# A change to a kernel

A Trainium2 kernel in raw Bass. Each change is traced through the code before it is run; then its result is given, and at the end why.

## The inputs

From the reference program:

~~~python
kernel_name = 'mk_gps_d1_gnn_r32_85af66'
~~~

The reference program's inputs, by name, type and shape:

~~~text
x: float32 [3125, 256]
src: int32 [50000]
dst: int32 [50000]
L0_gnn_W1: float32 [256, 128]
L0_gnn_b1: float32 [128]
L0_gnn_W2: float32 [128, 256]
L0_gnn_b2: float32 [256]
L0_mix_t: float32 [4]
L0_mix_w_qkv: float32 [256, 384]
L0_mix_mem_kv: float32 [2, 4, 32, 4]
L0_mix_w_out: float32 [128, 256]
L0_mix_b_out: float32 [256]
L0_mix_g_out: float32 [256]
L0_mix_g_pre: float32 [256]
L0_ffn_router_w: float32 [8, 256]
L0_ffn_w1: float32 [8, 256, 256]
L0_ffn_b1: float32 [8, 256]
L0_ffn_w2: float32 [8, 256, 256]
L0_ffn_b2: float32 [8, 256]
~~~

## The kernel

This version passes the check below. Parts that the changes do not touch are left out, as marked.

~~~python
from contextlib import ExitStack
import concourse.bass as bass
from concourse import mybir
ALU = mybir.AluOpType
ACT = mybir.ActivationFunctionType
AX = mybir.AxisListType
F32 = mybir.dt.float32
BF16 = mybir.dt.bfloat16
F16 = mybir.dt.float16
F32R = mybir.dt.float32r
I32 = mybir.dt.int32
P = 128
NODES, DIM, HID, EDGES = 3125, 256, 128, 50000
HEADS, HEAD_DIM, MEM = 4, 32, 4
EXPERTS = 8
W = 5
PT = 125
C = 5
SLOTS = C * W
WINDOWS = NODES // W
EDGE_TILES = -(-EDGES // P)
TCH = -(-EDGE_TILES // P)
TLAST = EDGE_TILES - (TCH - 1) * P
STEPS = 1024
CH = STEPS // P
KEYS = SLOTS * W
NO_NODE = 4000
NO_KEY = 1000.0
UNIT = 8
GROUP = 4
UNITS = P // UNIT
PAIR = 2
BUFFERS = 3
SPILLED = CH - BUFFERS
SECOND_ORDER = [*range(SPILLED, CH), *range(SPILLED)]
QKV = 3 * HID
assert EDGE_TILES + WINDOWS - 1 <= STEPS and SLOTS * PT == NODES
TILE_GROUPS = [(n, min(4, SLOTS - n)) for n in range(0, SLOTS, 4)]
class Steps:
    def __init__(self, eng, sem):
        self.eng, self.sem, self.n, self.base = eng, sem, 0, 0
    def did(self, ins):
        ins.then_inc(self.sem, 1)
        self.n += 1
    def wait(self):
        self.eng.wait_ge(self.sem, self.base + self.n)
    def enter(self, i, per):
        self.start, self.per, self.base = self.n, per, i * per
    def leave(self, count):
        assert self.n - self.start == self.per, (self.n - self.start, self.per)
        self.n, self.base = self.start + count * self.per, 0
def gps_layer(nc, x, src, dst, gnn_w1, gnn_b1, gnn_w2, gnn_b2, w_qkv, mem_kv, w_out, b_out, g_out,
              g_pre, router_w, moe_w1, moe_b1, moe_w2, moe_b2, out):
    ctx = ExitStack()
    with ctx:
        def sb(name, shape, dt, scope=ctx):
            return scope.enter_context(nc.sbuf_tensor(name, shape, dt))
        def sem(name):
            return ctx.enter_context(nc.semaphore(name))
        psA, psB, psC, psD = (ctx.enter_context(nc.psum_tensor(f"ps{n}", [P, 1024], F32)) for n in "ABCD")
# ... lines 61 to 74 left out
        scale = sb("scale", [P, 2], F32)
# ... lines 76 to 86 left out
        eb1 = sb("eb1", [P, 2 * EXPERTS], F32)
        comb = sb("comb", [P, SLOTS, EXPERTS], F32)
        SUMS_BYTES = (2 * CH * W * HID * 2 + W * HID * 4 + W * P * 4)
        COUNTS_BYTES = KEYS * P * 2
        HOT_BYTES = 2 * UNIT * (P + KEYS) * 2
        HS2_BYTES = SLOTS * 2 * HID * 2
        COUNTS_AT = SUMS_BYTES + HS2_BYTES + HOT_BYTES
        with ExitStack() as st:
            used = 0
            def early(name, shape, dt):
                nonlocal used
                size = {F32: 4, I32: 4, F16: 2, BF16: 2}[dt]
                for n in shape[1:]:
                    size *= n
                used += size
                return sb(name, shape, dt, st)
            def up_to(offset, name):
                nonlocal used
                assert used <= offset, (name, used, offset)
                if used < offset:
                    sb(f"before_{name}", [P, (offset - used) // 2], F16, st)
                used = offset
# ... lines 109 to 136 left out
            ctx_m = early("ctx_m", [P, P], F32)
            ctxT = early("ctxT", [P, P], F32)
            wmix = early("wmix", [P, DIM], F32)
            zinv = early("zinv", [P, 1], F32)
            wout = early("wout", [P, DIM], F32)
            qT = early("qT", [P, 2, 4 * PT], F32)
            up_to(SUMS_BYTES, "hs2")
            src_slot = early("src_slot", [P, TCH, P], F32)
            q_r = early("q_r", [P, TCH, P], F16)
            q_wt = early("q_wt", [P, TCH, P], F16)
            q_b = early("q_b", [P, TCH, P], F16)
            q_key = early("q_key", [P, TCH, P], F16)
            outside = early("outside", [P, STEPS], BF16)
            r_in = early("r_in", [P, STEPS], BF16)
            iota_s = early("iota_s", [P, STEPS], F16)
            tile_at = early("tile_at", [P, TCH, STEPS], F16)
            up_to(COUNTS_AT, "counts")
            e_dst = early("e_dst", [P, TCH, P], I32)
            e_src = early("e_src", [P, TCH, P], I32)
            dst_w = early("dst_w", [P, TCH, P], I32)
            src_w = early("src_w", [P, TCH, P], I32)
            src_c = early("src_c", [P, TCH, P], I32)
            src_d = early("src_d", [P, TCH, P], F32)
            past = early("past", [P, TCH, STEPS], F16)
            r_hot = early("r_hot", [P, W, STEPS], BF16)
            up_to(COUNTS_AT + COUNTS_BYTES, "second_counts")
            xn = early("xn", [P, SLOTS, DIM], F32)
            up_to(COUNTS_AT + 2 * COUNTS_BYTES, "qkv")
            qkv = early("qkv", [P, SLOTS, QKV + 1], F32)
            gout_all = early("gout_all", [P, DIM], F32)
            mix = qkv[:, :, HID:QKV]
        with ExitStack() as st:
            part2 = sb("part2", [P, 2, CH, W * HID], F16, st)
            post = sb("post", [P, W * HID], F32, st)
            aggT = sb("aggT", [P, W, P], F32, st)
            experts_from = st.pop_all()
            hs2 = sb("hs2", [P, SLOTS, 2, HID], F16, st)
            hot_b = sb("hot_b", [P, 2, UNIT // PAIR, P, PAIR], BF16, st)
            hot_k = sb("hot_k", [P, 2, UNIT // PAIR, KEYS, PAIR], BF16, st)
            counts = sb("counts", [P, BUFFERS, P, KEYS], F16, st)
            counts5 = counts[:, :, :, :].rearrange("p r s (a d) -> p r a d s", d=W)
        kept = nc.dram_tensor("kept_counts", [SPILLED, P, P * KEYS], F16).ap()
        with ExitStack() as st:
            w_hi = sb("w_hi", [P, 2, EXPERTS, 2, DIM], F32R, st)
            with ExitStack() as raw:
                w_raw = sb("w_raw", [P, 2, EXPERTS, 2, DIM], F32, raw)
# ... lines 183 to 247 left out
        acc_mixed = sem("acc_mixed")
        acc_xn_ok = sem("acc_xn_ok")
        hot_ready = sem("hot_ready")
        built = sem("built")
        counts_ok = sem("counts_ok")
        summed = sem("summed")
        sums_high_ok = sem("sums_high_ok")
        sums_low_ok = sem("sums_low_ok")
        tok_ok = sem("tok_ok")
        tok_added = sem("tok_added")
        token_high_ok = sem("token_high_ok")
        token_full_ok = sem("token_full_ok")
        token_low_ok = sem("token_low_ok")
# ... lines 261 to 285 left out
        hs_low_ok = sem("hs_low_ok")
# ... lines 287 to 298 left out
        HALVES = ((0, 312, 0), (311, 314, 1))
        assert HALVES[1][0] + HALVES[1][1] == W * PT
        def out_place(f, d):
            bank = (3 * f + d // 2) % 4
            at = 512 * (bank % 2) + DIM * (d % 2)
            return (psC, psD)[bank // 2][0:PT, at:at + DIM]
        TOKEN_PARTS = ((0, 0, W, psA[:, 0:W * P]), (1, 0, 3, psA[:, W * P:8 * P]), (1, 3, W, psC[:, 512:512 + 2 * P]))
        x_v = x.rearrange("(c p m) f -> p c (m f)", p=PT, m=W)
        acc_v = acc[:, :, :].rearrange("p (c m) f -> p c (m f)", m=W)
        @block.sync
        def _(sp):
            full = (TCH - 1) * P
            n_last = EDGES // P - full
            tail = EDGES - (EDGES // P) * P
            sp.wait_ge(pads, 4)
            for e_sb, e in ((e_dst, dst), (e_src, src)):
                sp.dma_start(e_sb[:, 0:TCH - 1, :], e[0:full * P].rearrange("(c p e) -> p c e", p=P, e=P)).then_inc(in_edges, 16)
                sp.dma_start(e_sb[0:n_last, TCH - 1, :], e[full * P:(full + n_last) * P].rearrange("(p e) -> p e", e=P)).then_inc(in_edges, 16)
                sp.dma_start(e_sb[n_last:n_last + 1, TCH - 1, 0:tail], e[(full + n_last) * P:EDGES].rearrange("(p e) -> p e", p=1)).then_inc(in_edges, 16)
            ends = dst[0:(EDGES // P) * P].rearrange("(t e) -> t e", e=P)[:, P - 1:P]
            sp.dma_start(prev_dst[1:P, 0:1], ends[0:P - 1, :], allow_slow_non_contiguous=True).then_inc(in_edges, 16)
            for c in range(1, TCH):
                k = P if c < TCH - 1 else TLAST
                sp.dma_start(prev_dst[0:k, c:c + 1], ends[c * P - 1:c * P - 1 + k, :],
                             allow_slow_non_contiguous=True).then_inc(in_edges, 16)
            for lo, hi in ((0, 112), (112, PT)):
                sp.dma_start(acc_v[lo:hi], x_v[lo:hi]).then_inc(in_x, 16)
            loads = [
                (wcat[:, :, 0:HID], gnn_w1.rearrange("(k p) f -> p k f", p=P)),
                (wcat[:, :, HID:HID + QKV], w_qkv.rearrange("(k p) f -> p k f", p=P)),
                (mem_k[:, :], mem_kv[0].rearrange("h d m -> (h d) m")),
                (mem_v[:, :], mem_kv[1].rearrange("h d m -> (h d) m")),
                (wout[:, :], w_out),
                (w2g[:, :], gnn_w2),
                (b1_all[:, :], gnn_b1.rearrange("(a f) -> a f", a=1).to_broadcast([P, HID])),
                (b2_all[:, :], gnn_b2.rearrange("(a f) -> a f", a=1).to_broadcast([P, DIM])),
                (bout_all[:, :], b_out.rearrange("(a f) -> a f", a=1).to_broadcast([P, DIM])),
                (gout_all[:, :], g_out.rearrange("(a f) -> a f", a=1).to_broadcast([P, DIM])),
                (gpre[:, 0:1], g_pre[0:P].rearrange("(p a) -> p a", a=1)),
                (gpre[:, 1:2], g_pre[P:DIM].rearrange("(p a) -> p a", a=1)),
                (rw_nat[:, :], router_w),
                (eb2_raw[0:EXPERTS, :], moe_b2),
                (eb2_raw[32:32 + EXPERTS, :], moe_b2),
                (eb2_raw[64:64 + EXPERTS, :], moe_b2),
                (eb1_nat[:, :], moe_b1.rearrange("e (h p) -> (e h) p", p=P)),
            ]
            for to, frm in loads:
                sp.dma_start(to, frm).then_inc(in_w, 16)
            assert len(loads) == 17
            for k in range(SPILLED):
                sp.wait_ge(counts_ok, UNITS * (k + 1))
                sp.dma_start(kept[k], counts[:, k % BUFFERS].rearrange("p s j -> p (s j)")).then_inc(kept_ok[k], 16)
            for k in range(SPILLED):
                sp.wait_ge(kept_ok[k], 16)
                sp.wait_ge(summed, CH + k + 1)
                sp.dma_start(counts[:, (SPILLED + k) % BUFFERS].rearrange("p s j -> p (s j)"),
                             kept[k]).then_inc(back_ok[k], 16)
            sp.wait_ge(summed, 2 * CH)
            for i, w, loaded in ((0, moe_w1, in_w1), (1, moe_w2, in_w2)):
                sp.dma_start(w_raw[:, i, :, :, :].rearrange("p e k f -> p (e k) f"), w.rearrange("e (k p) f -> p (e k) f", p=P)).then_inc(loaded, 16)
            out_v = out.rearrange("(c p m) f -> p c (m f)", p=PT, m=W)
            for c in range(C):
                sp.wait_ge(weighted, 4 + 3 * EXPERTS * (c + 1))
                for lo, hi in ((0, 112), (112, PT)):
                    sp.dma_start(out_v[lo:hi, c], acc_v[lo:hi, c]).then_inc(stored, 16)
            sp.wait_ge(stored, 32 * C)
        IN_W = 16 * 17
        IN_EDGES = 16 * 10
        @block.gpsimd
        def _(pool):
            pool.memset(e_dst[:, TCH - 1, :], NO_NODE).then_inc(pads, 1)
            pool.memset(e_src[:, TCH - 1, :], 0).then_inc(pads, 1)
            pool.memset(prev_dst[:, :], 0).then_inc(pads, 1)
            pool.memset(eb2_raw[:, :], 0).then_inc(pads, 1)
            kw = dict(allow_small_or_imprecise_dtypes=True)
            pool.iota(t_of[:, :], [[P, TCH]], base=0, channel_multiplier=1, **kw).then_inc(consts, 1)
            pool.iota(iota_s[:, :], [[1, STEPS]], base=0, channel_multiplier=0, **kw).then_inc(consts, 1)
            pool.iota(t_of16[:, :], [[P, TCH]], base=0, channel_multiplier=1, **kw).then_inc(consts, 1)
            pool.iota(s_of[:, :], [[P, CH]], base=0, channel_multiplier=1, **kw).then_inc(consts, 1)
            pool.iota(ident_row[:, :], [[1, P]], base=0, channel_multiplier=0, **kw).then_inc(consts, 1)
            pool.iota(ident_col[:, :], [[0, 1]], base=0, channel_multiplier=1, **kw).then_inc(consts, 1)
            pool.iota(iota_j[:, :, :], [[1, P], [0, PAIR]], base=0, channel_multiplier=0, **kw).then_inc(consts, 1)
            pool.memset(ones16[:, :], 1.0).then_inc(consts, 1)
            pool.memset(ones_row[:, :], 1.0).then_inc(consts, 1)
            for n, i in enumerate((1, 0)):
                if n:
                    pool.wait_ge(merged, 2 * C)
                    pool.memset(comb3[:], 0.0).then_inc(comb3_clear, 1)
                pool.wait_ge(w_hi_ok, n + 1)
                pool.tensor_tensor(w_lo[:, i], w_raw[:, i], w_hi[:, i].bitcast(F32), ALU.subtract).then_inc(w_lo_ok, 1)
        CONSTS = 9
        FIRST = 9
        assert FIRST + P // UNIT == SLOTS
        @block.vector
        def _(v):
# ... lines 394 to 471 left out
            def hot_unit(slot, column):
                cols = bass.ds(column, UNIT)
                for hot, n, val in ((hot_b, P, brow), (hot_k, KEYS, key)):
                    pairs = UNIT // PAIR
                    v.tensor_tensor(hot[:, slot], iota_j[:, 0:n, :].unsqueeze(1).to_broadcast([P, pairs, n, PAIR]),
                                    val[:, cols].rearrange("p (g s) -> p g s", g=pairs).unsqueeze(2).to_broadcast([P, pairs, n, PAIR]),
                                    ALU.is_equal).then_inc(hot_ready, 1)
            qv = qkv[0:PT, :, 0:HID].rearrange("p n (h d) -> p n h d", h=HEADS)
            qr = qred[0:PT, :].rearrange("p (n h) -> p n h", h=HEADS)
            def q_block(c):
                sl = slice(W * c, W * c + W)
                return qv[:, sl], qr[:, sl], qr[:, sl].unsqueeze(3).to_broadcast([PT, W, HEADS, HEAD_DIM])
            def q_softmax_end(c):
                q, r, rb = q_block(c)
                v.wait_ge(q_exp, c + 1)
                st.did(v.tensor_reduce(r, q, AX.X, ALU.add))
                st.wait()
                st.did(v.reciprocal(r, r))
                st.wait()
                v.tensor_tensor(q, q, rb, ALU.mult).then_inc(q_done, 1)
            def block_done(c):
                q, r, rb = q_block(c)
                v.wait_ge(projected_qkv_ok, W * c + W)
                h = hs[0:PT, W * c:W * c + W, :]
                v.tensor_tensor(h, h, dinv[0:PT, W * c:W * c + W].unsqueeze(2).to_broadcast([PT, W, HID]), ALU.mult).then_inc(hs_ok, 1)
                st.did(v.tensor_reduce(r, q, AX.X, ALU.max))
                st.wait()
                v.tensor_tensor(q, q, rb, ALU.subtract).then_inc(q_sub, 1)
                st.did(v.tensor_reduce(kmax_of[0:PT, c, :], qkv[0:PT, W * c:W * c + W, HID:2 * HID].rearrange("p n f -> p f n"), AX.X, ALU.max))
                v.wait_ge(hs_ok, c + 1)
                st.did(v.tensor_reduce(hs_max[0:PT, c + 1:c + 2], h.rearrange("p d f -> p (d f)"), AX.X, ALU.max, apply_absolute_value=True))
            def add_xn(c):
                a = acc[0:PT, W * c:W * c + W, :]
                v.tensor_tensor(a, a, xn[0:PT, W * c:W * c + W, :], ALU.add).then_inc(xn_free, 1)
            def add_b2(c):
                a = acc[0:PT, W * c:W * c + W, :]
                v.wait_ge(xn_free, c + 1)
                v.tensor_tensor(a, a, b2_all[0:PT, :].unsqueeze(1).to_broadcast([PT, W, DIM]), ALU.add).then_inc(acc_xn_ok, 1)
            def add_mix(c):
                m = mix[0:PT, W * c:W * c + W, :]
                for n in range(W * c, W * c + W):
                    ins = v.scalar_tensor_tensor(mix[0:PT, n, :], mix[0:PT, n, :], mnorm[0:PT, n:n + 1], gout_all[0:PT, :], ALU.mult, ALU.mult)
                    ins.then_inc(mix_scaled, 1)
                v.wait_ge(acc_xn_ok, c + 1)
                v.wait_ge(mix_scaled, W * c + W)
                a = acc[0:PT, W * c:W * c + W, :]
                v.tensor_tensor(a, a, m, ALU.add).then_inc(acc_mixed, 1)
# ... lines 519 to 569 left out
            def hs_low(c, n):
                v.wait_ge(hs_high_ok, n + 1)
                v.scalar_tensor_tensor(hs2[0:PT, bass.ds(W * c, W), 1, :], hs[0:PT, bass.ds(W * c, W), :], scale[0:PT, 0:1],
                                       hs2[0:PT, bass.ds(W * c, W), 0, :], ALU.mult, ALU.subtract).then_inc(hs_low_ok, 1)
# ... lines 574 to 599 left out
            v.wait_ge(attention_pe, 4)
            v.tensor_copy(ctxT[:], psB[:, 0:P]).then_inc(attention_dve, 1)
            v.wait_ge(router_in, 1)
            v.tensor_copy(wr[:], psD[:, 0:2 * EXPERTS].rearrange("p (k e) -> p k e", k=2)).then_inc(router_ok, 1)
# ... lines 604 to 607 left out
            v.wait_ge(attention_pe, 5)
            v.tensor_copy(wmix[:], psB[:, 256:256 + DIM]).then_inc(attention_dve, 1)
            for g, (n0, tiles) in enumerate(TILE_GROUPS):
                v.wait_ge(attended, g + 1)
# ... lines 612 to 619 left out
            v.nop().then_inc(second_ok, 2)
            v.wait_ge(norm_ok, 1)
            for c in range(C):
                add_mix(c)
            v.wait_ge(projected_h_ok, SLOTS)
            st.wait()
            def sums_low(place, chunk, nth):
                v.wait_ge(sums_high_ok, nth + 1)
                v.scalar_tensor_tensor(part2[:, 1, chunk, :], (psB, psC)[place % 2][:, 0:W * HID], 1.0 / P, part2[:, 0, chunk, :],
                                       ALU.mult, ALU.subtract).then_inc(sums_low_ok, 1)
            for layer in range(2):
                if layer == 0:
                    for k in range(CH):
                        for unit in range(UNITS * (k + 1) + 2, min(UNITS * (k + 2) + 2, UNITS * CH)):
                            v.wait_ge(built, 2 * unit - 2)
                            hot_unit(unit % 2, UNIT * unit)
                        sums_low(k, k, k)
                else:
                    for i, k in enumerate(SECOND_ORDER):
                        sums_low(i, k, CH + i)
                post_v = post[0:PT, :].rearrange("p (d f) -> p d f", d=W)
                if layer == 0:
                    for c in range(C):
                        v.wait_ge(hs_ok, c + (C + 1))
                        dv = dinv[0:PT, W * c:W * c + W].unsqueeze(2).to_broadcast([PT, W, HID])
                        v.wait_ge(merged, c + 1)
# ... lines 646 to 651 left out
                        st.wait()
                        v.scalar_tensor_tensor(hs[0:PT, bass.ds(W * c, W), :], post_v, 0.0, dv, ALU.max, ALU.mult).then_inc(hs_ok, 1)
                        v.wait_ge(hs_ok, c + (C + 2))
                        st.did(v.tensor_reduce(hs_max[0:PT, bass.ds(c + 1, 1)], hs[0:PT, bass.ds(W * c, W), :].rearrange("p d f -> p (d f)"),
# ... lines 656 to 661 left out
            def token_low(c):
                v.wait_ge(token_high_ok, c + 1)
                cols = slice(W * PT * c, W * PT * (c + 1))
                v.tensor_tensor(tokT_lo[:, :, cols], tokT[:], tokT_hi[:, :, cols].bitcast(F32), ALU.subtract).then_inc(token_low_ok, 1)
# ... lines 666 to 744 left out
            def add_bias2(g, n0, tiles):
                v.wait_ge(bias2_in, g + 1)
                a = acc[0:PT, bass.ds(n0, tiles), :]
                v.tensor_tensor(a, a, (psC, psD)[g % 2][0:PT, 0:DIM * tiles].rearrange("p (t f) -> p t f", f=DIM), ALU.add).then_inc(bias2_ok, 1)
# ... lines 749 to 752 left out
            def take(base, c, f):
                v.wait_ge(down, base + (f + 3))
                v.wait_ge(weighted, 3 * base + (3 * f + 4))
                for d in range(W):
                    a = acc[0:PT, bass.ds(W * c + d, 1), :].rearrange("p a f -> p (a f)")
                    cw = comb[0:PT, bass.ds(W * c + d, 1), f:f + 1].rearrange("p a e -> p (a e)")
                    y = v.scalar_tensor_tensor(a, out_place(f, d), cw, a, ALU.mult, ALU.add)
                    if d % 2 or d == W - 1:
                        y.then_inc(weighted, 1)
# ... lines 762 to 774 left out
        def _(pe):
# ... lines 776 to 804 left out
            def transposes(n):
                pe.wait_ge(xn_ok, n + 1)
                if n >= 2:
                    pe.wait_ge(xn_transposed_ok, n - 1)
                for k in range(2):
                    m = pe.transpose(psB[:, 512 * (n % 2) + P * k:512 * (n % 2) + P * k + PT], xn[0:PT, n, P * k:P * k + P], ident[0:PT, 0:PT])
                m.then_inc(xn_transposed, 1)
            def project(n):
                if n == 0:
                    pe.wait_ge(wcat_ok, 2)
                pe.wait_ge(xn_transposed_ok, n + 1)
                if n >= 2:
                    pe.wait_ge(projected_h_ok, n - 1)
                    pe.wait_ge(projected_qkv_ok, n - 1)
                for k in range(2):
                    m = pe.matmul(psC[0:PT, 512 * (n % 2):512 * (n % 2) + 512], xnT[:, n % 2, k, :], wcat[:, k, :], start=(k == 0), stop=(k == 1))
                m.then_inc(projected, 1)
            def build(g, j, slot, ps):
                if j % 2 == 0:
                    pe.wait_ge(hot_ready, g + 2)
                    if g >= 4:
                        pe.wait_ge(counts_ok, g // 2 - 1)
                bank = 512 * (j % 2)
                for q in range(GROUP):
                    m = pe.matmul(ps[:, bank + KEYS * q:bank + KEYS * q + KEYS], hot_b[:, slot, (GROUP * (j % 2) + q) // PAIR, :, q % PAIR],
                                  hot_k[:, slot, (GROUP * (j % 2) + q) // PAIR, :, q % PAIR],
                                  start=True, stop=True)
                m.then_inc(built, 1)
# ... lines 833 to 843 left out
            def spread_scale(layer):
                pe.wait_ge(max_ok, layer + 1)
                pe.transpose(psD[0:1, 768:768 + PT], hs_max[0:PT, 0:1], ident[0:PT, 0:PT]).then_inc(max_in, 1)
                pe.wait_ge(pow_ok, layer + 1)
                pe.matmul(psD[:, 896:898], ones_row[:, :], top_hs[:, 2:4], start=True, stop=True).then_inc(pow_in, 1)
            pe.wait_ge(attention_dve, 1)
            pe.wait_ge(counts_ok, UNITS)
            pe.transpose(psA[:, 0:PT], kmax[0:PT, :], ident[0:PT, 0:PT]).then_inc(attention_pe, 1)
            pe.wait_ge(attention_dve, 3)
            pe.wait_ge(projected_qkv_ok, SLOTS)
            pe.transpose(psB[0:MEM, 0:P], mem_k[:], ident[:, :])
            pe.transpose(psB[0:MEM, 256:256 + P], mem_v[:], ident[:, :])
            pe.matmul(psA[:, 256:256 + P], kmax_mat[:], ident[:, :], start=True, stop=True).then_inc(attention_pe, 1)
            spread_scale(0)
            pe.wait_ge(attention_dve, 9)
# ... lines 859 to 862 left out
            pe.wait_ge(k_exp, C + 1)
            pe.matmul(psB[:, 512:512 + P + 1], memkT[:], memvT[:], start=False, stop=True).then_inc(attention_pe, 1)
            pe.wait_ge(attention_dve, 13)
            pe.transpose(psB[:, 0:P], ctx_m[:], ident[:, :]).then_inc(attention_pe, 1)
            pe.wait_ge(attention_dve, 14)
            pe.matmul(psB[:, 256:256 + DIM], ctxT[:], wout[:], start=True, stop=True).then_inc(attention_pe, 1)
            pe.wait_ge(q_done, C)
            def q_transposes(g):
                if g >= 2:
                    pe.wait_ge(q_transposed_ok, g - 1)
                n0, tiles = TILE_GROUPS[g]
                for t in range(tiles):
                    m = pe.transpose(psD[:, 512 * (g % 2) + PT * t:512 * (g % 2) + PT * t + PT], qkv[0:PT, n0 + t, 0:HID], ident[0:PT, 0:PT])
                m.then_inc(q_transposed, 1)
# ... lines 877 to 886 left out
                pe.wait_ge(q_transposed_ok, g + 1)
                if g >= 2:
                    pe.wait_ge(attended_ok, g - 1)
                for t in range(tiles):
                    m = pe.matmul((psC, psB)[g % 2][0:PT, DIM * t:DIM * t + DIM], qT[:, g % 2, PT * t:PT * t + PT], wmix[:], start=True, stop=True)
                m.then_inc(attended, 1)
            def add_slot(buf, par, a, start):
                ca = counts5[0:PT, buf, a, :, :]
                ha = hs2[0:PT, a, :, :]
                for d in range(W):
                    for part in range(2):
                        m = pe.matmul((psB, psC)[par][:, HID * d:HID * d + HID], ca[:, d, :], ha[:, part, :],
                                      start=start and part == 0 and d % 4 == 0, stop=part == 1, skip_group_check=True)
                return m
            def merge(c, used, ps=psD):
                pe.wait_ge(merge_used, used)
                for lo, hi in ((0, 512), (512, W * HID)):
                    for k in range(CH):
                        for part in range(2):
                            m = pe.matmul(ps[0:PT, lo:hi], sel[:, k, bass.ds(PT * c, PT)], part2[:, part, k, lo:hi],
                                          start=(k == 0 and part == 0), stop=(k == CH - 1 and part == 1))
                m.then_inc(merged, 1)
            pe.nop().then_inc(down, 2)
            pe.wait_ge(consts, 9)
            pe.nop().then_inc(second_in, 1)
            pe.wait_ge(attended_ok, len(TILE_GROUPS))
            for layer in range(2):
                if layer == 0:
                    for k in range(CH):
                        pe.wait_ge(counts_ok, UNITS * (k + 1))
                        if k >= 2:
                            pe.wait_ge(sums_low_ok, k - 1)
                        pe.wait_ge(hs_low_ok, 1)
                        add_slot(k % BUFFERS, k % 2, 0, True)
                        due = 1
                        for j in range(2 * UNITS if k < CH - 1 else 0):
                            g = 2 * UNITS * (k + 1) + j
                            build(g, j, j // 2 % 2, (psA, psD)[j // 2 % 2])
                            while 2 * UNITS * due < (SLOTS - 3) * (j + 1):
                                if k == 0 and due % W == 0:
                                    pe.wait_ge(hs_low_ok, due // W + 1)
                                add_slot(k % BUFFERS, k % 2, due, False)
                                due += 1
                        for a in range(due, SLOTS):
                            m = add_slot(k % BUFFERS, k % 2, a, False)
                        m.then_inc(summed, 1)
                    pe.wait_ge(sums_low_ok, CH)
                    pe.wait_ge(counts_ok, UNITS * CH)
                    for c in range(C):
                        merge(c, max(c, 1), (psD, psA)[c % 2])
                else:
                    spread_scale(layer)
                    for i, k in enumerate(SECOND_ORDER):
                        if i >= BUFFERS:
                            pe.wait_ge(back_ok[k], 16)
                        pe.wait_ge(sums_low_ok, CH + i - 1)
                        for a in range(SLOTS):
                            if i == 0 and a % W == 0:
                                pe.wait_ge(hs_low_ok, C + a // W + 1)
                            m = add_slot((SPILLED + i) % BUFFERS, i % 2, a, a == 0)
                        m.then_inc(summed, 1)
                    pe.wait_ge(sums_low_ok, 2 * CH - 1)
            def merge_transposed(c):
                if c:
                    pe.wait_ge(second_sums_ok, 2 * c)
                for d in range(W):
                    o = psD[:, PT * d:PT * d + PT] if d < 4 else psD[:, 512:512 + PT]
                    for part in range(2):
                        pe.matmul(o, hs2[0:PT, W * c + d, part, :], diag[0:PT, 0:PT], start=part == 0, stop=False)
                    for k in SECOND_ORDER:
                        if k == SECOND_ORDER[-1] and c == 0 and d == 0:
                            pe.wait_ge(sums_low_ok, 2 * CH)
                        for part in range(2):
                            m = pe.matmul(o, part2[:, part, k, HID * d:HID * d + HID], sel[:, k, PT * c:PT * c + PT],
                                          start=False, stop=(k == SECOND_ORDER[-1] and part == 1))
                m.then_inc(merged, 1)
            def times_w2(c):
                pe.wait_ge(second_sums_ok, 2 * c + 2)
                pe.wait_ge(second_ok, 2 * c + 2)
                for d in range(W):
                    o = psB[0:PT, DIM * d:DIM * d + DIM] if d < 4 else psC[0:PT, 0:DIM]
                    m = pe.matmul(o, aggT[:, d, 0:PT], w2g[:], start=True, stop=True)
                m.then_inc(second_in, 1)
            def token_transposes(c):
                pe.wait_ge(tok_ok, c + 1)
                pe.wait_ge(token_full_ok, 3 * c + 3)
                for j in range(2 * W):
                    o = psA[:, P * j:P * j + PT] if j < 8 else psC[:, 512 + P * (j - 8):512 + P * (j - 8) + PT]
                    m = pe.transpose(o, tok[0:PT, j % W, P * (j // W):P * (j // W) + P], ident[0:PT, 0:PT])
                m.then_inc(tok_transposed, 1)
            THREE = ((0, 0), (0, 1), (1, 0))
            def logits(c):
                pe.wait_ge(token_full_ok, 3 * c + 6)
                for d in range(W):
                    out_cols = psC[0:PT, bass.ds(768 + EXPERTS * W * c + EXPERTS * d, EXPERTS)]
                    for k in range(2):
                        m = pe.matmul(out_cols, tokT[:, k, PT * d:PT * d + PT], wr[:, k, :], start=(k == 0), stop=(k == 1))
                m.then_inc(logit_in, 1)
# ... lines 985 to 996 left out
            def comb_transposes(g, tiles):
                if g == 0:
                    pe.wait_ge(comb3_ok, 1)
                if g >= 2:
                    pe.wait_ge(comb_transposed_ok, g - 1)
                for t in range(tiles):
                    m = pe.transpose(psA[0:96, 512 * (g % 2) + PT * t:512 * (g % 2) + PT * t + PT], comb3[0:PT, 4 * g + t, :], ident[0:PT, 0:PT])
                m.then_inc(comb_transposed, 1)
            def bias2(g, tiles):
                pe.wait_ge(comb_transposed_ok, g + 1)
                if g >= 2:
                    pe.wait_ge(bias2_ok, g - 1)
                for t in range(tiles):
                    m = pe.matmul((psC, psD)[g % 2][0:PT, DIM * t:DIM * t + DIM], combT[:, g % 2, PT * t:PT * t + PT], eb2[:], start=True, stop=True)
                m.then_inc(bias2_in, 1)
# ... lines 1012 to 1016 left out
            def up(E, c, e):
                for h in range(2):
                    pe.wait_ge(hidden_ok, 2 * E + (h + 3))
                    for n, (at, size, _) in enumerate(HALVES):
                        for i, (a, b) in enumerate(THREE):
                            for k in range(2):
                                m = pe.matmul((psA, psB)[h][:, 512 * n:512 * n + size], (w_hi, w_lo)[a][:, 0, e, k, P * h:P * h + P],
                                              (tokT_hi, tokT_lo)[b][:, k, bass.ds(W * PT * c + at, size)],
                                              start=(i == 0 and k == 0), stop=(i == 2 and k == 1))
                    m.then_inc(upped, 1)
# ... lines 1027 to 1046 left out
        def _(act):
# ... lines 1048 to 1053 left out
            def xn_copy(n):
                act.wait_ge(xn_transposed, n + 1)
                if n >= 2:
                    act.wait_ge(projected, n - 1)
                act.copy(xnT[:, n % 2, :, :], psB[:, 512 * (n % 2):512 * (n % 2) + 256].rearrange("p (k q) -> p k q", k=2)[:, :, 0:PT]).then_inc(xn_transposed_ok, 1)
            def q_exponential(c):
                act.wait_ge(q_sub, c + 1)
                act.activation(qkv[0:PT, W * c:W * c + W, 0:HID], qkv[0:PT, W * c:W * c + W, 0:HID], ACT.Exp).then_inc(q_exp, 1)
            def take_counts(unit):
                k, u = unit // UNITS, unit % UNITS
                if u == 0 and k == 2:
                    act.wait_ge(acc_mixed, C)
                if u == 0 and k >= BUFFERS:
                    act.wait_ge(summed, k - BUFFERS + 1)
                    act.wait_ge(kept_ok[k - BUFFERS], 16)
                act.wait_ge(built, 2 * unit + 2)
                act.copy(counts[:, k % BUFFERS, UNIT * u:UNIT * u + UNIT, :].rearrange("p (h s) j -> p h (s j)", h=2),
                         (psA, psD)[unit % 2][:, :].rearrange("p (h x) -> p h x", h=2)[:, :, 0:GROUP * KEYS]).then_inc(counts_ok, 1)
            xn_copy(0)
            for n in range(SLOTS):
                if n + 1 < SLOTS:
                    xn_copy(n + 1)
                act.wait_ge(projected, n + 1)
                act.copy(hs[0:PT, n, :], psC[0:PT, 512 * (n % 2):512 * (n % 2) + HID]).then_inc(projected_h_ok, 1)
                act.activation(qkv[0:PT, n, 0:QKV], psC[0:PT, 512 * (n % 2) + HID:512 * (n % 2) + 512], ACT.Copy,
                               scale=xnorm[0:PT, n:n + 1]).then_inc(projected_qkv_ok, 1)
                if n == FIRST - 4:
                    act.wait_ge(degree_ok, 1)
# ... lines 1082 to 1093 left out
            def hs_high(layer):
                act.wait_ge(scale_ok, layer + 1)
                with act.Fori(0, C) as c:
                    act.activation(hs2[0:PT, bass.ds(W * c, W), 0, :], hs[0:PT, bass.ds(W * c, W), :], ACT.Copy, scale=scale[0:PT, 0:1]).then_inc(hs_high_ok, 1)
            hs_high(0)
            def squares(g):
                act.wait_ge(attended_ok, g + 1)
                for n in range(4 * g, min(4 * g + 4, SLOTS)):
                    sa.did(act.activation(xn[0:PT, n, :], mix[0:PT, n, :], ACT.Square, accum_out=small[0:PT, 2, n:n + 1]))
            act.wait_ge(xn_free, C)
            for g, (n0, tiles) in enumerate(TILE_GROUPS):
                act.wait_ge(q_transposed, g + 1)
                if g >= 2:
                    act.wait_ge(attended, g - 1)
                act.copy(qT[:, g % 2, 0:PT * tiles], psD[:, 512 * (g % 2):512 * (g % 2) + PT * tiles]).then_inc(q_transposed_ok, 1)
                if g >= 2:
                    squares(g - 2)
# ... lines 1111 to 1113 left out
            act.activation(small[0:PT, 3, :], small[0:PT, 2, :], ACT.Sqrt).then_inc(attended_norm_ok, 1)
            act.nop().then_inc(hidden_ok, 4)
            act.nop().then_inc(token_full_ok, 3)
            act.preload_act_table(ACT.Copy)
            act.wait_ge(acc_xn_ok, C)
            for layer in range(2):
                def sums_high(place, chunk, nth):
                    act.wait_ge(summed, nth + 1)
                    act.activation(part2[:, 0, chunk, :], (psB, psC)[place % 2][:, 0:W * HID], ACT.Copy, scale=1.0 / P).then_inc(sums_high_ok, 1)
                if layer == 0:
                    for k in range(CH):
                        for unit in range(UNITS * (k + 1), min(UNITS * (k + 2), UNITS * CH)):
                            take_counts(unit)
                        sums_high(k, k, k)
                    hs_high(1)
                else:
                    act.wait_ge(merged, C)
                    for i, k in enumerate(SECOND_ORDER):
                        sums_high(i, k, CH + i)
            def agg_copy(c):
                act.wait_ge(merged, C + c + 1)
                act.wait_ge(second_in, c + 1)
                act.copy(aggT[:, 0:4, 0:PT], psD[:, 0:4 * PT].rearrange("p (d q) -> p d q", d=4)).then_inc(second_sums_ok, 1)
                act.copy(aggT[:, 4, 0:PT], psD[:, 512:512 + PT]).then_inc(second_sums_ok, 1)
            def std(c):
                act.wait_ge(var_ok, c + 2)
                act.activation(small[0:PT, 3, 0:W], small[0:PT, 2, 0:W], ACT.Sqrt).then_inc(std_ok, 1)
            def token_high(c):
                act.wait_ge(tok_transposed, c + 1)
                if c:
                    act.wait_ge(logit_in, c)
                    act.wait_ge(token_low_ok, c)
                for k, d0, d1, ps in TOKEN_PARTS:
                    act.copy(tokT[:, k, PT * d0:PT * d1].rearrange("p (d q) -> p d q", q=PT),
                             ps.rearrange("p (d q) -> p d q", q=P)[:, :, 0:PT]).then_inc(token_full_ok, 1)
                act.wait_ge(token_full_ok, 3 * c + 6)
                act.copy(tokT_hi[:, :, W * PT * c:W * PT * (c + 1)], tokT[:]).then_inc(token_high_ok, 1)
            def weights_high(i):
                act.wait_ge((in_w1, in_w2)[i], 16)
                act.copy(w_hi[:, i], w_raw[:, i]).then_inc(w_hi_ok, 1)
            agg_copy(0)
            for c in range(C):
# ... lines 1156 to 1168 left out
            for g in range(7):
                size = PT * (4 if g < 6 else 1)
                act.wait_ge(comb_transposed, g + 1)
                if g >= 2:
                    act.wait_ge(bias2_in, g - 1)
                act.copy(combT[:, g % 2, 0:size], psA[0:96, 512 * (g % 2):512 * (g % 2) + size]).then_inc(comb_transposed_ok, 1)
            act.preload_act_table(ACT.Gelu)
            act.wait_ge(router_ok, 2)
# ... lines 1177 to 1190 left out
_INS = ['x', 'src', 'dst', 'L0_gnn_W1', 'L0_gnn_b1', 'L0_gnn_W2', 'L0_gnn_b2', 'L0_mix_w_qkv', 'L0_mix_mem_kv', 'L0_mix_w_out',
        'L0_mix_b_out', 'L0_mix_g_out', 'L0_mix_g_pre', 'L0_ffn_router_w', 'L0_ffn_w1', 'L0_ffn_b1', 'L0_ffn_w2', 'L0_ffn_b2']
_OUTS = [((NODES, DIM), 'float32')]
def kernel(**inputs):
# ... lines 1195 to 1200 left out
    for name in _INS:
        a = _np.ascontiguousarray(inputs[name])
        arrays[f"in_{name}_dram"] = a
        args.append(nc.dram_tensor(f"in_{name}_dram", a.shape, _mybir.dt.from_np(a.dtype), kind="ExternalInput").ap())
    for i, (shape, dtype) in enumerate(_OUTS):
        dt = _mybir.dt.from_np(_np.dtype(dtype))
        args.append(nc.dram_tensor(f"out_{i}_dram", shape, dt, kind="ExternalOutput").ap())
# ... lines 1208 to 1212 left out
~~~

## The check

Each version is built for the chip and then run in the instruction-level simulator with its race detector on. The run must end, and the outputs must be finite and agree with the reference within bounds. A version can fail by a data race, a semaphore race, a deadlock, NaN or inf, wrong values, a read of memory that it has not written, or a refusal by the build. The simulator fills memory that was never written with NaN and refuses most reads of bytes that still belong to an earlier tile.

## Change 1, to the kernel above

~~~diff
--- before.py
+++ after.py
@@ -33,6 +33,8 @@
 BUFFERS = 3
 SPILLED = CH - BUFFERS
 SECOND_ORDER = [*range(SPILLED, CH), *range(SPILLED)]
+SUM_GROUPS = ((0, 1), (2, 3), (4,))
+SG = len(SUM_GROUPS)
 QKV = 3 * HID
 assert EDGE_TILES + WINDOWS - 1 <= STEPS and SLOTS * PT == NODES
 TILE_GROUPS = [(n, min(4, SLOTS - n)) for n in range(0, SLOTS, 4)]
@@ -90,7 +92,7 @@
         COUNTS_BYTES = KEYS * P * 2
         HOT_BYTES = 2 * UNIT * (P + KEYS) * 2
         HS2_BYTES = SLOTS * 2 * HID * 2
-        COUNTS_AT = SUMS_BYTES + HS2_BYTES + HOT_BYTES
+        COUNTS_AT = SUMS_BYTES + HS2_BYTES + HOT_BYTES + 2 * 2 * HID * 4
         with ExitStack() as st:
             used = 0
             def early(name, shape, dt):
@@ -149,6 +151,7 @@
             outside = early("outside", [P, STEPS], BF16)
             r_in = early("r_in", [P, STEPS], BF16)
             iota_s = early("iota_s", [P, STEPS], F16)
+            gout_all = early("gout_all", [P, DIM], F32)
             tile_at = early("tile_at", [P, TCH, STEPS], F16)
             up_to(COUNTS_AT, "counts")
             e_dst = early("e_dst", [P, TCH, P], I32)
@@ -163,7 +166,6 @@
             xn = early("xn", [P, SLOTS, DIM], F32)
             up_to(COUNTS_AT + 2 * COUNTS_BYTES, "qkv")
             qkv = early("qkv", [P, SLOTS, QKV + 1], F32)
-            gout_all = early("gout_all", [P, DIM], F32)
             mix = qkv[:, :, HID:QKV]
         with ExitStack() as st:
             part2 = sb("part2", [P, 2, CH, W * HID], F16, st)
@@ -173,6 +175,7 @@
             hs2 = sb("hs2", [P, SLOTS, 2, HID], F16, st)
             hot_b = sb("hot_b", [P, 2, UNIT // PAIR, P, PAIR], BF16, st)
             hot_k = sb("hot_k", [P, 2, UNIT // PAIR, KEYS, PAIR], BF16, st)
+            sum_both = sb("sum_both", [P, 2, 2 * HID], F32, st)
             counts = sb("counts", [P, BUFFERS, P, KEYS], F16, st)
             counts5 = counts[:, :, :, :].rearrange("p r s (a d) -> p r a d s", d=W)
         kept = nc.dram_tensor("kept_counts", [SPILLED, P, P * KEYS], F16).ap()
@@ -251,6 +254,8 @@
         built = sem("built")
         counts_ok = sem("counts_ok")
         summed = sem("summed")
+        sums_out = sem("sums_out")
+        sums_added = sem("sums_added")
         sums_high_ok = sem("sums_high_ok")
         sums_low_ok = sem("sums_low_ok")
         tok_ok = sem("tok_ok")
@@ -305,6 +310,14 @@
         TOKEN_PARTS = ((0, 0, W, psA[:, 0:W * P]), (1, 0, 3, psA[:, W * P:8 * P]), (1, 3, W, psC[:, 512:512 + 2 * P]))
         x_v = x.rearrange("(c p m) f -> p c (m f)", p=PT, m=W)
         acc_v = acc[:, :, :].rearrange("p (c m) f -> p c (m f)", m=W)
+        def sum_bank(g, d):
+            return (psB[:, 0:512], psB[:, 512:1024], psC[:, 0:512])[g][:, 2 * HID * (d % 2):2 * HID * (d % 2) + 2 * HID]
+        def sum_part(part, k, g):
+            return part2[:, part, k, 2 * HID * g:2 * HID * g + HID * len(SUM_GROUPS[g])]
+        def sum_parts(g):
+            return (psB[:, 0:512], psB[:, 512:1024], psC[:, 0:2 * HID])[g].rearrange("p (d q f) -> p d q f", q=2, f=HID)
+        def sum_place(k, g):
+            return sum_both[:, (SG * k + g) % 2, 0:HID * len(SUM_GROUPS[g])]
         @block.sync
         def _(sp):
             full = (TCH - 1) * P
@@ -350,10 +363,10 @@
                 sp.dma_start(kept[k], counts[:, k % BUFFERS].rearrange("p s j -> p (s j)")).then_inc(kept_ok[k], 16)
             for k in range(SPILLED):
                 sp.wait_ge(kept_ok[k], 16)
-                sp.wait_ge(summed, CH + k + 1)
+                sp.wait_ge(summed, SG * (CH + k + 1))
                 sp.dma_start(counts[:, (SPILLED + k) % BUFFERS].rearrange("p s j -> p (s j)"),
                              kept[k]).then_inc(back_ok[k], 16)
-            sp.wait_ge(summed, 2 * CH)
+            sp.wait_ge(summed, SG * 2 * CH)
             for i, w, loaded in ((0, moe_w1, in_w1), (1, moe_w2, in_w2)):
                 sp.dma_start(w_raw[:, i, :, :, :].rearrange("p e k f -> p (e k) f"), w.rearrange("e (k p) f -> p (e k) f", p=P)).then_inc(loaded, 16)
             out_v = out.rearrange("(c p m) f -> p c (m f)", p=PT, m=W)
@@ -623,20 +636,45 @@
                 add_mix(c)
             v.wait_ge(projected_h_ok, SLOTS)
             st.wait()
-            def sums_low(place, chunk, nth):
-                v.wait_ge(sums_high_ok, nth + 1)
-                v.scalar_tensor_tensor(part2[:, 1, chunk, :], (psB, psC)[place % 2][:, 0:W * HID], 1.0 / P, part2[:, 0, chunk, :],
+            def sums_add(nth, g):
+                v.wait_ge(sums_out, SG * nth + g + 1)
+                to = sum_place(nth, g).rearrange("p (d f) -> p d f", f=HID)
+                v.tensor_tensor(to, sum_parts(g)[:, :, 0, :], to, ALU.add).then_inc(sums_added, 1)
+            def sums_low(chunk, nth, g):
+                v.wait_ge(sums_high_ok, SG * nth + g + 1)
+                v.scalar_tensor_tensor(sum_part(1, chunk, g), sum_place(nth, g), 1.0 / P, sum_part(0, chunk, g),
                                        ALU.mult, ALU.subtract).then_inc(sums_low_ok, 1)
             for layer in range(2):
                 if layer == 0:
+                    due = {UNITS // 2 - 1: 0, UNITS - 3: 1}
                     for k in range(CH):
-                        for unit in range(UNITS * (k + 1) + 2, min(UNITS * (k + 2) + 2, UNITS * CH)):
-                            v.wait_ge(built, 2 * unit - 2)
-                            hot_unit(unit % 2, UNIT * unit)
-                        sums_low(k, k, k)
+                        for r in range(UNITS if k < CH - 1 else 0):
+                            unit = UNITS * (k + 1) + 2 + r
+                            if unit < UNITS * CH:
+                                v.wait_ge(built, 2 * unit - 2)
+                                hot_unit(unit % 2, UNIT * unit)
+                            if r in due:
+                                g = due[r]
+                                if g:
+                                    sums_low(k, k, g - 1)
+                                elif k:
+                                    sums_low(k - 1, k - 1, SG - 1)
+                                sums_add(k, g)
+                        if k == CH - 1:
+                            sums_low(k - 1, k - 1, SG - 1)
+                            for g in range(SG - 1):
+                                sums_add(k, g)
+                                sums_low(k, k, g)
+                            sums_add(k, SG - 1)
+                            sums_low(k, k, SG - 1)
+                        else:
+                            sums_low(k, k, SG - 2)
+                            sums_add(k, SG - 1)
                 else:
                     for i, k in enumerate(SECOND_ORDER):
-                        sums_low(i, k, CH + i)
+                        for g in range(SG):
+                            sums_add(CH + i, g)
+                            sums_low(k, CH + i, g)
                 post_v = post[0:PT, :].rearrange("p (d f) -> p d f", d=W)
                 if layer == 0:
                     for c in range(C):
@@ -890,14 +928,18 @@
                 for t in range(tiles):
                     m = pe.matmul((psC, psB)[g % 2][0:PT, DIM * t:DIM * t + DIM], qT[:, g % 2, PT * t:PT * t + PT], wmix[:], start=True, stop=True)
                 m.then_inc(attended, 1)
-            def add_slot(buf, par, a, start):
-                ca = counts5[0:PT, buf, a, :, :]
-                ha = hs2[0:PT, a, :, :]
-                for d in range(W):
-                    for part in range(2):
-                        m = pe.matmul((psB, psC)[par][:, HID * d:HID * d + HID], ca[:, d, :], ha[:, part, :],
-                                      start=start and part == 0 and d % 4 == 0, stop=part == 1, skip_group_check=True)
-                return m
+            SUM_LIST = [(g, a, d) for g, ds in enumerate(SUM_GROUPS) for a in range(SLOTS) for d in ds]
+            def add_sum(buf, i, nth):
+                g, a, d = SUM_LIST[i]
+                first, last = d == SUM_GROUPS[g][0], d == SUM_GROUPS[g][-1]
+                if a == 0 and first and nth:
+                    pe.wait_ge(sums_added, SG * (nth - 1) + g + 1)
+                if nth % CH == 0 and g == 0 and first and a % W == 0:
+                    pe.wait_ge(hs_low_ok, C * (nth // CH) + a // W + 1)
+                m = pe.matmul(sum_bank(g, d), counts5[0:PT, buf, a, d, :], hs2[0:PT, a, :, :].rearrange("p q f -> p (q f)"),
+                              start=a == 0 and first, stop=a == SLOTS - 1, skip_group_check=True)
+                if a == SLOTS - 1 and last:
+                    m.then_inc(summed, 1)
             def merge(c, used, ps=psD):
                 pe.wait_ge(merge_used, used)
                 for lo, hi in ((0, 512), (512, W * HID)):
@@ -914,23 +956,16 @@
                 if layer == 0:
                     for k in range(CH):
                         pe.wait_ge(counts_ok, UNITS * (k + 1))
-                        if k >= 2:
-                            pe.wait_ge(sums_low_ok, k - 1)
-                        pe.wait_ge(hs_low_ok, 1)
-                        add_slot(k % BUFFERS, k % 2, 0, True)
-                        due = 1
+                        due = 0
                         for j in range(2 * UNITS if k < CH - 1 else 0):
                             g = 2 * UNITS * (k + 1) + j
                             build(g, j, j // 2 % 2, (psA, psD)[j // 2 % 2])
-                            while 2 * UNITS * due < (SLOTS - 3) * (j + 1):
-                                if k == 0 and due % W == 0:
-                                    pe.wait_ge(hs_low_ok, due // W + 1)
-                                add_slot(k % BUFFERS, k % 2, due, False)
+                            while 2 * UNITS * due < (len(SUM_LIST) - 6) * (j + 1):
+                                add_sum(k % BUFFERS, due, k)
                                 due += 1
-                        for a in range(due, SLOTS):
-                            m = add_slot(k % BUFFERS, k % 2, a, False)
-                        m.then_inc(summed, 1)
-                    pe.wait_ge(sums_low_ok, CH)
+                        for i in range(due, len(SUM_LIST)):
+                            add_sum(k % BUFFERS, i, k)
+                    pe.wait_ge(sums_low_ok, SG * CH)
                     pe.wait_ge(counts_ok, UNITS * CH)
                     for c in range(C):
                         merge(c, max(c, 1), (psD, psA)[c % 2])
@@ -939,13 +974,9 @@
                     for i, k in enumerate(SECOND_ORDER):
                         if i >= BUFFERS:
                             pe.wait_ge(back_ok[k], 16)
-                        pe.wait_ge(sums_low_ok, CH + i - 1)
-                        for a in range(SLOTS):
-                            if i == 0 and a % W == 0:
-                                pe.wait_ge(hs_low_ok, C + a // W + 1)
-                            m = add_slot((SPILLED + i) % BUFFERS, i % 2, a, a == 0)
-                        m.then_inc(summed, 1)
-                    pe.wait_ge(sums_low_ok, 2 * CH - 1)
+                        for n in range(len(SUM_LIST)):
+                            add_sum((SPILLED + i) % BUFFERS, n, CH + i)
+                    pe.wait_ge(sums_low_ok, SG * (2 * CH - 1))
             def merge_transposed(c):
                 if c:
                     pe.wait_ge(second_sums_ok, 2 * c)
@@ -955,7 +986,7 @@
                         pe.matmul(o, hs2[0:PT, W * c + d, part, :], diag[0:PT, 0:PT], start=part == 0, stop=False)
                     for k in SECOND_ORDER:
                         if k == SECOND_ORDER[-1] and c == 0 and d == 0:
-                            pe.wait_ge(sums_low_ok, 2 * CH)
+                            pe.wait_ge(sums_low_ok, SG * 2 * CH)
                         for part in range(2):
                             m = pe.matmul(o, part2[:, part, k, HID * d:HID * d + HID], sel[:, k, PT * c:PT * c + PT],
                                           start=False, stop=(k == SECOND_ORDER[-1] and part == 1))
@@ -1064,7 +1095,7 @@
                 if u == 0 and k == 2:
                     act.wait_ge(acc_mixed, C)
                 if u == 0 and k >= BUFFERS:
-                    act.wait_ge(summed, k - BUFFERS + 1)
+                    act.wait_ge(summed, SG * (k - BUFFERS + 1))
                     act.wait_ge(kept_ok[k - BUFFERS], 16)
                 act.wait_ge(built, 2 * unit + 2)
                 act.copy(counts[:, k % BUFFERS, UNIT * u:UNIT * u + UNIT, :].rearrange("p (h s) j -> p h (s j)", h=2),
@@ -1117,19 +1148,28 @@
             act.preload_act_table(ACT.Copy)
             act.wait_ge(acc_xn_ok, C)
             for layer in range(2):
-                def sums_high(place, chunk, nth):
-                    act.wait_ge(summed, nth + 1)
-                    act.activation(part2[:, 0, chunk, :], (psB, psC)[place % 2][:, 0:W * HID], ACT.Copy, scale=1.0 / P).then_inc(sums_high_ok, 1)
+                def sums_high(chunk, nth, g):
+                    if SG * nth + g >= 2:
+                        act.wait_ge(sums_low_ok, SG * nth + g - 1)
+                    act.wait_ge(summed, SG * nth + g + 1)
+                    act.copy(sum_place(nth, g).rearrange("p (d f) -> p d f", f=HID), sum_parts(g)[:, :, 1, :]).then_inc(sums_out, 1)
+                    act.wait_ge(sums_added, SG * nth + g + 1)
+                    act.activation(sum_part(0, chunk, g), sum_place(nth, g), ACT.Copy, scale=1.0 / P).then_inc(sums_high_ok, 1)
                 if layer == 0:
+                    due = {UNITS // 2 - 1: 0, UNITS - 3: 1}
                     for k in range(CH):
-                        for unit in range(UNITS * (k + 1), min(UNITS * (k + 2), UNITS * CH)):
-                            take_counts(unit)
-                        sums_high(k, k, k)
+                        for r in range(UNITS if k < CH - 1 else 0):
+                            take_counts(UNITS * (k + 1) + r)
+                            if r in due:
+                                sums_high(k, k, due[r])
+                        for g in range(SG - 1 if k < CH - 1 else 0, SG):
+                            sums_high(k, k, g)
                     hs_high(1)
                 else:
                     act.wait_ge(merged, C)
                     for i, k in enumerate(SECOND_ORDER):
-                        sums_high(i, k, CH + i)
+                        for g in range(SG):
+                            sums_high(k, CH + i, g)
             def agg_copy(c):
                 act.wait_ge(merged, C + c + 1)
                 act.wait_ge(second_in, c + 1)
~~~

### Trace

1. The diff, in order.
- Constants: `SUM_GROUPS` = ((0,1),(2,3),(4,)), `SG` = 3.
- `COUNTS_AT` grows by 2*2*128*4 = 2048 bytes.
- `gout_all` moves from after `qkv` to between `iota_s` and `tile_at`.
- New `sum_both` [P, 2, 256] F32 after `hot_k`; new semaphores `sums_out`, `sums_added`.
- New views: `sum_bank`, `sum_parts` (psB banks 0 and 1, psC bank 0), `sum_part`, `sum_place`.
- SP: `summed` thresholds times `SG`.
- Vector: `sums_add`, and `sums_low` per group.
- TensorE: `add_slot` becomes `add_sum`, with high and low halves side by side, 256 columns; thresholds scaled.
- ScalarE: `take_counts` threshold; `sums_high` per group, with a copy to `sum_both`.

2. Layout. `part2` is 2*8*640*2 = 20480 bytes, `post` 2560, `aggT` 2560, so SUMS_BYTES = 25600. `hs2` is 12800 bytes, at 25600..38400. `hot_b` is 4096, at 38400..42496. `hot_k` is 4000, to 46496. `sum_both` is 2048, to 48544, which is the new COUNTS_AT. Early tensors from 25600, by the `used` count: `src_slot` to 27648, four `q_*` to 31744, `outside` to 33792, `r_in` to 35840, `iota_s` to 37888, `gout_all` to 38912, `tile_at` to 47104. `assert used <= offset` holds against 48544, so this layout check does not refuse it.

3. Who shares the new bytes of `gout_all`? The early stack is closed before `part2` is allocated, and the `up_to` names state the overlay. Its first bytes are in `hs2` slot 24 (25600 + 24*512 = 37888). The rest are in the start of `hot_b`, slot 0. Before the change it followed `qkv`: by the `used` count 46496 + 64000 + 38500 = 148996, beyond the end of `counts` at 142496. It had no tenant there in the overlay from `part2` to `counts`.

4. When is `gout_all` last read? Only the load and `add_mix` are printed: `v.scalar_tensor_tensor(mix[0:PT, n, :], ..., gout_all[0:PT, :], ALU.mult, ALU.mult)`, called after `v.wait_ge(norm_ok, 1)`, behind the loop with `v.wait_ge(attended, g + 1)`.

5. Is `hs2` slot 24 written before that? ScalarE issues `hs_high(0)` before its loop of `act.copy(qT...)`. `act.wait_ge(scale_ok, layer + 1)` and `with act.Fori(0, C)` write slots 20..24 on the last trip. ScalarE's queue is strict FIFO. The `attended` matmuls wait for `q_transposed_ok`, raised by those later copies. So part 0 of slot 24 is rewritten before `add_mix`, with a FIFO and semaphore chain between them. The low half is written by `hs_low`; its call lines are left out.

6. Is `hot_b` slot 0 written before it too? In the layer loop the first `hot_unit` is unit 18, so units 0..17 belong to earlier, partly omitted code. TensorE has `pe.wait_ge(counts_ok, UNITS)` before the first attention transpose, so unit 0 was built from `hot_b` slot 0 long before `add_mix`. The loaded weights are therefore gone: columns 128..255 hold pairs of bf16 0/1, read as fp32 0, 1.0 or a tiny value.

7. Does another load restore `gout_all`? The SP list holds one load, at the start, and no other is printed. `add_mix` multiplies `mix` by foreign bytes for all 25 slots, then adds it to `acc`. The result is wrong on every schedule.

8. Finite or not? The first columns read two fp16 of `hs2` as one fp32: the fp32 exponent becomes 8*e + the top three mantissa bits of the odd element. An fp16 of 2^10 (e = 25) reads as 2^73; 2^14 (e = 29) as 2^105. Finite fp16 bits never give exponent 255, so the read itself is not NaN. `make_scale` is left out, but `1.0 / P` on sums of up to 128 rows fits a scale that puts `hs` high in the fp16 range. If values that high are among the bytes read, `acc` then holds numbers whose square passes fp32's 2^128. The later variance (`var_ok`, `ACT.Sqrt`) squares them on lines left out, so inf there is likely rather than proved; otherwise the output is finite and far off.

9. Could it be reported as a race? ScalarE's write reaches the Vector read through `attended`. The load against `hot_b` depends on where Vector waits on `in_w`, which is left out. Open, not claimed.

10. PSUM accumulation. Group 0 holds d = 0 and 1, at columns 0 and 256 of psB bank 0. `start=a == 0 and first` clears the whole bank's bits once; d = 1 then finds clear bits and overwrites, as the Trainium skill's PSUM page allows for disjoint columns. Group 2 uses psC columns 0..255. Refill waits `sums_added >= 3*(nth-1)+g+1`; that add follows `sums_out`, so both PSUM readers have finished. Closed.

11. `sum_both` reuse. Trip n = 2 uses slot 0 again: ScalarE waits `sums_low_ok >= 1`, meaning trip 0's last reader is done. n = 47 waits for 46. Copy, add, high and low are each chained by a semaphore. `sums_add` takes one PSUM input and one SBUF input, which is legal for VectorE. Closed.

12. Deadlock in the interleave? `SUM_LIST` has 50+50+25 = 125 entries. With (125-6)*(j+1)/32, entry 49 is issued at j = 13 and entry 99 at j = 26, within units r = 6 and r = 13. ScalarE takes group 0 after r = 7 and group 1 after r = 13, so `summed` arrives without a later build. Vector at r = 7 has already issued hot unit r = 9. At k = 7 Vector runs low(6,2), then add/low for 0, 1, 2; ScalarE runs groups 0, 1, 2. The counts meet 24 and 48. No cycle.

13. Scaled thresholds: SP's `SG * (CH + k + 1)` marks all three groups of a chunk, and `SG * (2 * CH - 1)` frees the last but one chunk. `hs_low_ok` becomes C*(nth//8)+a//5+1, matching the old values. Closed.

14. Weighing. The sum pipeline holds. The certain fault is the moved `gout_all`, overwritten by `hs2` slot 24 and `hot_b` slot 0 before `add_mix`. A finite but wrong output is the rival, and a race on the load a lesser one. The forecast is overflow to inf or NaN in the later variance, from fp16 pairs read as huge fp32 weights.

Verdict before the run: it produces NaN or inf (chance of passing: 4 in 100).

### Result

The version read memory that it had not written, or went out of bounds.

~~~text
RuntimeError: Attempt to read data for sbuf tensor gout_all (id: 77) accessed memory that's potentially conflicting with
  - hs2 (line 59, 
~~~

## Trying a fix

Steps 3 to 6 found this fault. The message names `gout_all` (id: 77) and `hs2`, the tenant of slot 24 there, and is cut after `line 59`. A repair can give `gout_all` bytes with no writer before `add_mix`: those of `sum_both`, 46496 to 48544, serve without lengthening the early stack.

~~~diff
--- before.py
+++ after.py
@@ -152,6 +152,7 @@
             r_in = early("r_in", [P, STEPS], BF16)
             iota_s = early("iota_s", [P, STEPS], F16)
+            tile_at = early("tile_at", [P, TCH, STEPS], F16)
+            up_to(COUNTS_AT - 2 * 2 * HID * 4, "sum_both")
             gout_all = early("gout_all", [P, DIM], F32)
-            tile_at = early("tile_at", [P, TCH, STEPS], F16)
             up_to(COUNTS_AT, "counts")
             e_dst = early("e_dst", [P, TCH, P], I32)
~~~

By the `used` count, `tile_at` now ends at 46080, a 416-byte filler reaches 46496, and `gout_all` ends at 47520, below `COUNTS_AT` = 48544. The first `sum_both` write waits for `summed` 1, hence for `hot_ready` 46, raised by hot units issued after the last `mix_scaled` wait. So every weight read precedes it. The remaining risk is a second fault in the sum pipeline that this read hid; the total space is unchanged. Chance of passing: 88 in 100.

The patched version passed the check.

The run confirms that the new place lets the version pass, with the 416-byte filler and the `sum_both` overlay together; the patched version was not run on a chip. The patch cures the fault: the gains now keep their bytes until `add_mix` has read them. The order argued for the new place takes `add_mix` as the last reader and the hot units before 18 as 36 counts of `hot_ready`; both rest in part on lines left out. It adds no wait and gives up no part of the change, only the bytes between `iota_s` and `tile_at` as the place of `gout_all`.

## Why change 1 failed

The deciding rule is the one that the message shows: the simulator refuses most reads, under the old name, of bytes that another tensor has taken. It ends the run at the read, whatever the values would have become.

Before the change the place of `gout_all` after `qkv` protected it, as it lay past the end of `counts`.

A chip would be harmed: by the code, `mix` would be scaled by foreign bytes. Not run.

The trace in hindsight. The forecast was not right: the cause was found in steps 3 to 6, but the failure was named as inf or NaN, and the simulator refused the read first.

Step 5 decided the cause. Step 14 is false in "The forecast is overflow to inf or NaN in the later variance": the refusal comes at a read of `gout_all`, and the printed reads are those of `add_mix`, before that variance. Step 6 is incomplete in "0, 1.0 or a tiny value": two bf16 ones, 0x3F803F80, read as about 1.0019.

Step 8's overflow rested on the left-out `make_scale` and variance lines. For step 9, the run reported a conflicting read and not a race. The patched version passed with the sum pipeline of steps 10 to 13 unchanged, so the read hid no second fault that the check finds.

To carry over. When a tensor moves within an overlay of byte ranges, list the later tensors on its new bytes and check that its last read comes before their first write. If it does not, and waits order that write before the read, forecast for most reads the simulator's refusal of the read before any effect on the values.
